# A change to a kernel

A Trainium2 kernel in raw Bass. Each change is traced through the code before it is run; then its result is given, and at the end why.

## The inputs

From the reference program:

~~~python
kernel_name = 'mk_seq_preln_d1_jaxref_r2_7df2fe'
_drawn_inputs = setup_inputs
def setup_inputs(seed: int=0):
    np.random.seed(seed)
    _w = jnp.asarray
    def _L0_attn_setup():
        import jax, jax.numpy as jnp
        import numpy as np
        from jax import lax
        N_EMBD = 512
        N_HEAD = 16
        HEAD_DIM = N_EMBD // N_HEAD
        EPS = 1e-06
        B, T = (4, 1024)
        def _feature_map(x):
            return jax.nn.elu(x) + 1.0
        key = jax.random.key(seed)
        ks = jax.random.split(key, 5)
        scale = 1.0 / np.sqrt(N_EMBD)
        return {'x': jax.random.normal(ks[0], (B, T, N_EMBD), jnp.float32), 'W_attn': jax.random.normal(ks[1], (N_EMBD, 3 * N_EMBD), jnp.float32) * scale, 'b_attn': jax.random.normal(ks[2], (3 * N_EMBD,), jnp.float32) * 0.01, 'W_proj': jax.random.normal(ks[3], (N_EMBD, N_EMBD), jnp.float32) * scale, 'b_proj': jax.random.normal(ks[4], (N_EMBD,), jnp.float32) * 0.01}
    _L0_attn_in = _L0_attn_setup()
    def _L0_ffn_setup():
        import jax, jax.numpy as jnp
        import numpy as np
        FP8_MAX = 448.0
        SCALE = 1.0
        _FP8_DTYPE = getattr(jnp, 'float8_e4m3fn', jnp.float16)
        def quantize_e4m3(t, scale):
            return jnp.clip(t / scale, -FP8_MAX, FP8_MAX).astype(_FP8_DTYPE)
        key = jax.random.key(seed)
        kx, kw = jax.random.split(key)
        B, N, C, F = (8, 2048, 512, 512)
        x = jax.random.normal(kx, (B, N, C), dtype=jnp.float32)
        weight = jax.random.normal(kw, (F, C), dtype=jnp.float32) * 0.02
        bias = jnp.zeros((F,), dtype=jnp.float32)
        return {'x': x, 'weight': weight, 'bias': bias}
    _L0_ffn_in = _L0_ffn_setup()
    _d = {'L0_attn_x': _L0_attn_in['x'], 'L0_attn_W_attn': _L0_attn_in['W_attn'], 'L0_attn_b_attn': _L0_attn_in['b_attn'], 'L0_attn_W_proj': _L0_attn_in['W_proj'], 'L0_attn_b_proj': _L0_attn_in['b_proj'], 'L0_ffn_weight': _L0_ffn_in['weight'], 'L0_ffn_bias': _L0_ffn_in['bias']}
    _x0 = _d['L0_attn_x']
    _d['L0_attn_x'] = jax.random.normal(jax.random.fold_in(jax.random.key(seed), 1), (8, 1024, 512), dtype=_x0.dtype)
    del _x0
    return _d
def setup_inputs(seed=0):
    import zlib
    import numpy as np
    out = dict(_drawn_inputs(seed))
    spreads = {'L0_ffn_bias': (0.0, 0.1)}
    factors = {'L0_attn_b_attn': 4.521, 'L0_attn_b_proj': 4.684}
    for name, (base, spread) in spreads.items():
        noise = np.random.default_rng([zlib.crc32(name.encode()), seed]).standard_normal(out[name].shape)
        drawn = base * np.exp(spread * noise) if base else spread * noise
        out[name] = jnp.asarray(drawn.astype(out[name].dtype))
    for name, factor in factors.items():
        out[name] = (out[name] * factor).astype(out[name].dtype)
    return out
~~~

## The kernel

This version passes the check below. Parts that the changes do not touch are left out, as marked.

~~~python
from contextlib import ExitStack
import concourse.bass as bass
from concourse import mybir
ALU = mybir.AluOpType
ACT = mybir.ActivationFunctionType
AX = mybir.AxisListType
F32 = mybir.dt.float32
F32R = mybir.dt.float32r
F16 = mybir.dt.float16
BF16 = mybir.dt.bfloat16
F8 = mybir.dt.float8e4
I32 = mybir.dt.int32
D = 512
B = 8
T = 1024
P = 128
NT = B * T // P
NB = NT // 4
PER = T // P
LN_EPS = 1e-5
DEN_EPS = 1e-6
NX = 14
NR = 3
ORDER = (0, 4, 1, 5, 2, 6, 3, 7, 8, 9, 10, 11)
ORDER_0 = (0, 1, 2, 3, 4, 5, 6, 7, 8, 9, 10, 11)
FEATURES = (0, 4, 1, 5, 2, 6, 3, 7)
FEATURES_0 = (0, 1, 2, 3, 4, 5, 6, 7)
XB_ORDER = (*(m for n in range(8) for m in (n + 8, n)), *range(16, NT))
# ... lines 29 to 48 left out
    def wait_ge(self, sem, value):
        if self.seen.get(sem.name, 0) < value:
            self.e.wait_ge(sem, value)
            self.seen[sem.name] = value
def build(nc, x_d, wa_d, ba_d, wp_d, bp_d, wf_d, bf_d, out_d):
    ctx = ExitStack()
    with ctx:
        def sb(name, shape, dt):
            return ctx.enter_context(nc.sbuf_tensor(name, shape, dt))
        def psum(name):
            return ctx.enter_context(nc.psum_tensor(name, [P, 512], F32))
        def sem(name):
            return ctx.enter_context(nc.semaphore(f"s_{name}"))
# ... lines 62 to 66 left out
        ktok = sb("ktok", [P, 2, D], F32)
# ... lines 68 to 76 left out
        x2 = sb("x2", [P, 2, D], F32)
        x28 = sb("x28", [P, D], F8)
        x2b = sb("x2b", [P, 2, D], BF16)
        x2t = sb("x2t", [P, 2, 4, P], BF16)
        o16 = sb("o16", [P, 2, D], F16)
        wh = sb("wh", [P, 4, 3 * D], F16)
        wl = sb("wl", [P, 4, 3 * D], F16)
        wph = sb("wph", [P, 4, D], F16)
        wpl = sb("wpl", [P, 4, D], F16)
# ... lines 86 to 93 left out
        bv = sb("bv", [P, D], F32)
# ... lines 95 to 99 left out
        wm = sb("wm", [P, 36], F32)
        R = [psum(f"R{i}") for i in range(NR)]
        S = [psum(f"S{i}") for i in range(4)]
        Y = psum("Y")
        xth, xtl = xt[:, 0:4, :], xt[:, 4:8, :]
        UN = [wm[:, 7 * i + 4:7 * i + 5] for i in range(4)]
        UP = [wm[:, 7 * i + 5:7 * i + 6] for i in range(4)]
        UN_V, UN_P = wm[:, 33:34], wm[:, 34:35]
        raw = qkv[1][:, :, :].rearrange("p a n -> p (a n)").rearrange("p (k n) -> p k n", k=4)
        raw_p = xs[:, NX - 4:NX, :]
        xt0 = sm[:, :, :].rearrange("p a n -> p (a n)").bitcast(F16).rearrange("p (k n) -> p k n", k=8)
        w_f = rden[1][:, :, :]
        w_b = rden[1][:, 0:2, :].rearrange("p a n -> p (a n)").bitcast(BF16).rearrange("p (k n) -> p k n", k=4)
        w_lo = x2[:, 0, :].bitcast(F8).rearrange("p (k n) -> p k n", k=4)
        w_hi = x2[:, 1, :].bitcast(F8).rearrange("p (k n) -> p k n", k=4)
        s_x = [sem(f"xi{i}") for i in range(NX)]
        s_out = [sem(f"xo{i}") for i in range(NX)]
        s_wa = [sem(f"wa{i}") for i in range(3)]
        s_wf, s_wp, s_bqk, s_bva, s_bias = sem("wf"), sem("wp"), sem("bqk"), sem("bva"), sem("bias")
        s_wft = sem("wft")
        s_xt = [sem(f"xt{t}") for t in range(4)]
        s_x2t = [sem(f"x2t{i}") for i in range(2)]
        s_t1, s_qkv, s_den, s_lent, s_score = sem("t1"), sem("qkv"), sem("den"), sem("lent"), sem("score")
        s_ktr, s_delta, s_av, s_proj = sem("ktr"), sem("delta"), sem("av"), sem("proj")
        s_ffn, s_t2, s_most = sem("ffn"), sem("t2"), sem("most")
        s_xth, s_wh, s_relu, s_whi = sem("xth"), sem("wh"), sem("relu"), sem("whi")
        s_xhi, s_ktok, s_dene = sem("xhi"), sem("ktok"), sem("dene")
        s_top16, s_mid16, s_rden = sem("top16"), sem("mid16"), sem("rden")
        s_scopy, s_wph, s_x28, s_x2b = sem("scopy"), sem("wph"), sem("x28"), sem("x2b")
        s_yh, s_o16 = sem("yh"), sem("o16")
        s_bn1, s_var1, s_bn2, s_var2 = sem("bn1"), sem("var1"), sem("bn2"), sem("var2")
        s_peak, s_all, s_range, s_up = sem("peak"), sem("all"), sem("range"), sem("up")
        s_xtl = sem("xtl")
        s_wl, s_wfd, s_phi, s_vs, s_bv = sem("wl"), sem("wfd"), sem("phi"), sem("vs"), sem("bv")
        s_xlo, s_v, s_scan, s_carry = sem("xlo"), sem("v"), sem("scan"), sem("carry")
        s_wpl, s_dinv, s_rest, s_third, s_less = sem("wpl"), sem("dinv"), sem("rest"), sem("third"), sem("less")
        s_smd, s_state, s_y, s_x1, s_res = sem("smd"), sem("state"), sem("y"), sem("x1"), sem("res")
        s_ident, s_causal, s_pick, s_zeros, s_half = sem("ident"), sem("causal"), sem("pick"), sem("zeros"), sem("half")
        s_rs1, s_xn, s_rs2, s_x2, s_xb, s_x1b = sem("rs1"), sem("xn"), sem("rs2"), sem("x2"), sem("xb"), sem("x1b")
        s_qc = sem("qc")
        s_sel, s_yl, s_lend, s_part = sem("sel"), sem("yl"), sem("lend"), sem("part")
        bank = {}
        def four(t):
            return t.rearrange("p (g m) -> p g m", g=4)
# ... lines 144 to 154 left out
        def _(e):
# ... lines 156 to 165 left out
            def matmul(out, a, b, start, stop):
                return e.matmul(out, a, b, start=start, stop=stop, skip_group_check=True)
            def transposes(out, ins):
                for i, a in enumerate(ins):
                    last = e.transpose(out[:, i * P:(i + 1) * P], a, ident[:, :])
                return last
            def t1(m):
                out = take(("t1", m), s_xtl, m + 1)
                pe.wait_ge(s_ident, 2)
                pe.wait_ge(s_xn, m + 1)
                transposes(out, [xn[:, m % 2, k * P:(k + 1) * P] for k in range(4)]).then_inc(s_t1, 1)
            def most(i):
                out = take(("most", i), s_all, i + 1)
                pe.wait_ge(s_ident, 2)
                pe.wait_ge(s_peak, i + 1)
                matmul(out[:, 0:P], wm[:, 7 * i:7 * i + 1].broadcast_to([P, P]), ident[:, :], True, True).then_inc(s_most, 1)
            def proj_qkv(j, i):
                t = i - 8
                xh, xl = (xth, xtl) if j else (xt0[:, 0:4, :], xt0[:, 4:8, :])
                if i < 8:
                    out = take(("qkv", j, i), s_relu, phi_count(j, i))
# ... lines 187 to 212 left out
            def den(j):
                out = take(("den", j), s_dene, j + 1)
                pe.wait_ge(s_pick, 5)
                pe.wait_ge(s_qc, 4 * j + 4)
                for g in range(4):
                    mm = matmul(out[32 * g:32 * g + 32, :], pick[:, :, :].rearrange("p s h -> p (s h)"), cum[:, g, :],
                                True, True)
                mm.then_inc(s_den, 1)
            def lend_out(j, groups):
                for g in groups:
                    out = take(("lent", 4 * j + g), s_rden, 4 * j + g + 1)
                    pe.wait_ge(s_lend, 4)
                    pe.wait_ge(s_third, j + 1)
                    matmul(out[:, :], lend[:, g, :], inverse(j)[2], True, True).then_inc(s_lent, 1)
            def k_tokens(n):
                src, j, c, cols = parts(n)
                if n % PER == PER - 1:
                    return
                if n >= 2:
                    pe.wait_ge(s_y, n - 1)
                for g in range(4):
                    pe.wait_ge(s_phi, phi_count(j, 4 + g))
                transposes(Y, [src[:, 4 + g, cols] for g in range(4)]).then_inc(s_ktr, 1)
            def scores(n):
                src, j, c, cols = parts(n)
                for g in range(4):
                    pe.wait_ge(s_phi, phi_count(j, g))
                    pe.wait_ge(s_phi, phi_count(j, 4 + g))
                    for h in range(4):
                        rows = slice(32 * h, 32 * h + 32)
                        if n and g == 0:
                            if h < dve_heads(n - 1):
                                pe.wait_ge(s_smd, masked_dve(n - 1, h))
                            else:
                                pe.wait_ge(s_scopy, masked_act(n - 1, h))
                        mm = e.matmul(S[h][:, g * P:(g + 1) * P], src[rows, 4 + g, cols], src[rows, g, cols],
                                      start=True, stop=True)
                        if g == 3:
                            mm.then_inc(s_score, 1)
            def update(n):
# ... lines 253 to 255 left out
                out = take(("delta", n), s_state, state_count(n))
                pe.wait_ge(s_ktok, state_count(n))
                pe.wait_ge(s_v, n + 1)
                for g in range(4):
# ... lines 260 to 264 left out
            def values(n):
                src, j, c, cols = parts(n)
                first = n % PER == 0
                if n:
                    pe.wait_ge(s_y, n)
                if n + 1 < NT and (n + 1) % PER != PER - 1:
                    pe.wait_ge(s_ktok, state_count(n + 1))
                if not first:
                    pe.wait_ge(s_state, state_count(n - 1))
                    for g in range(4):
                        matmul(Y[:, g * P:(g + 1) * P], state[:, n % 2, g * P:(g + 1) * P], src[:, g, cols],
                               g == 0, False)
                pe.wait_ge(s_v, n + 1)
                for g in range(4):
                    for h in range(4):
                        if h < dve_heads(n):
                            pe.wait_ge(s_smd, masked_dve(n, h))
                        else:
                            pe.wait_ge(s_sel, masked_act(n, h))
                        col = (4 * g + h) * 32
                        mm = matmul(Y[32 * h:32 * h + 32, g * P:(g + 1) * P], src[:, 8 + c, col:col + 32],
                                    sm[:, h, g * P:(g + 1) * P], first and g == 0, True)
                mm.then_inc(s_av, 1)
            def proj(n):
                out = take(("proj", n), s_x1, n + 1)
                pe.wait_ge(s_wpl, 1)
                pe.wait_ge(s_yh, n + 1)
                for i, (b, g) in enumerate([(b, g) for b in (wph, wpl) for g in range(4)]):
                    matmul(out[:, :], yh[:, n % 2, g * P:(g + 1) * P], b[:, g, :], i == 0, False)
                pe.wait_ge(s_yl, n + 1)
                for g in range(4):
                    mm = matmul(out[:, :], yl[:, n % 2, g * P:(g + 1) * P], wph[:, g, :], False, g == 3)
                mm.then_inc(s_proj, 1)
            def t2(n):
                if n >= NT - 2:
                    out = take(("t2", n), s_x28, n + 1)
                    pe.wait_ge(s_x2, n + 1)
                    transposes(out, [x2[:, n % 2, k * P:(k + 1) * P] for k in range(4)]).then_inc(s_t2, 1)
            def ffn(n):
                out = take(("ffn", n), s_o16, n + 1)
# ... lines 305 to 311 left out
                mm.then_inc(s_ffn, 1)
            def ahead(j, s):
                if j < NB:
                    proj_qkv(j, ORDER[s])
                    if s == 10:
                        den(j)
            for m in range(3):
                t1(m)
            most(0)
            t1(3)
            for i in range(12):
                proj_qkv(0, i)
                if i in (0, 2):
                    most(1 if i == 0 else 2)
            k_tokens(0)
            den(0)
            most(3)
            for n in range(NT + 2):
                j, c = divmod(n, 4)
                if n < NT:
                    scores(n)
                    ahead(j + 1, 3 * c)
                    if j + 1 == NB:
                        proj(n - 1)
                    ahead(j + 1, 3 * c + 1)
                    if c == 0:
                        lend_out(j, (0, 1))
                if n == NT:
                    proj(NT - 1)
                if n >= 2:
                    t2(n - 2)
                if n < NT:
                    if n + 1 < NT:
                        k_tokens(n + 1)
                    ahead(j + 1, 3 * c + 2)
                    if c == 0:
                        lend_out(j, (2, 3))
                    values(n)
                    update(n)
                if 1 <= n < NT and j + 1 < NB:
                    proj(n - 1)
                if n >= 2:
                    ffn(n - 2)
        @block.scalar
        def _(e):
            act = Engine(e)
            def copy(out, in_, **more):
                return e.activation(out, in_, ACT.Copy, **more)
            def phi(j, i):
                dst = qkv[j % 2]
                u = phi_count(j, i) - 1
                act.wait_ge(s_qkv, qkv_count(j, i))
                act.wait_ge(s_bqk, 16)
                if j >= 2:
                    act.wait_ge(s_av, 4 * j - 4)
                    act.wait_ge(s_qc, 4 * (j - 2) + i % 4 + 1)
                elif j:
                    act.wait_ge(s_wl, 6)
                e.activation(dst[:, i, :], bank["qkv", j, i][:, :], ACT.Exp, scale=UN[i // 4], bias=bqk[:, i:i + 1])
                if u >= 2:
                    act.wait_ge(s_phi, u - 1)
                e.activation(rel[:, u % 2, :], bank["qkv", j, i][:, :], ACT.Relu, scale=UN[i // 4],
                             bias=bqk[:, i:i + 1]).then_inc(s_relu, 1)
            def attn_weight(i):
                cols = slice(i * 256, (i + 1) * 256)
                act.wait_ge(s_up, i // 2 + 1)
                copy(wh[:, :, cols], raw[:, :, cols], scale=UP[i // 2]).then_inc(s_wh, 1)
            def proj_weight():
                act.wait_ge(s_up, 4)
                copy(wph[:, :, :], raw_p, scale=UP[3]).then_inc(s_wph, 1)
            def ffn_half():
                act.wait_ge(s_wfd, 1)
                copy(w_hi, w_f, scale=0.5, saturate=False).then_inc(s_whi, 1)
            def ln1_parts(m):
                act.wait_ge(s_xn, m + 1)
                if m >= 8:
                    act.wait_ge(s_xt[m % 4], 16 * (m // 4 - 1))
                copy(xnhl[:, m % 4, 0, :], xn[:, m % 2, :]).then_inc(s_xhi, 1)
            def den(j):
                act.wait_ge(s_den, j + 1)
                if j >= 2:
                    act.wait_ge(s_y, 4 * j - 4)
                elif j:
                    act.wait_ge(s_wft, 64)
                copy(inverse(j)[0], bank["den", j][:, :], bias=DEN_EPS).then_inc(s_dene, 1)
            def den_top(j):
                act.wait_ge(s_dinv, j + 1)
                copy(inverse(j)[1], inverse(j)[0]).then_inc(s_top16, 1)
            def den_middle(j):
                act.wait_ge(s_rest, j + 1)
                copy(inverse(j)[1], inverse(j)[0]).then_inc(s_mid16, 1)
            def lend_out(j, groups):
                for g in groups:
                    act.wait_ge(s_lent, 4 * j + g + 1)
                    copy(rden[j % 2][:, g, :], bank["lent", 4 * j + g][:, :]).then_inc(s_rden, 1)
            def k_tokens(n):
                if n % PER == PER - 1:
                    return
                act.wait_ge(s_ktr, state_count(n))
                if n >= 2 and (n - 2) % PER != PER - 1:
                    act.wait_ge(s_delta, state_count(n - 2))
                copy(ktok[:, n % 2, :], Y[:, :]).then_inc(s_ktok, 1)
            def scores(n):
                for h in range(dve_heads(n), 4):
                    act.wait_ge(s_score, 4 * n + h + 1)
                    if n:
                        act.wait_ge(s_av, n)
                    else:
                        act.wait_ge(s_qkv, 12)
                    copy(sm[:, h, :], S[h][:, :]).then_inc(s_scopy, 1)
            def t2(n):
# ... lines 423 to 432 left out
                if n:
                    act.wait_ge(s_x2b, n)
                copy(x28[:, :], x2[:, i, :], saturate=False).then_inc(s_x28, 1)
                act.wait_ge(s_x28, n + 1)
                if n >= 2:
                    act.wait_ge(s_x2t[i], 16 * (n // 2))
                copy(x2b[:, i, :], x28[:, :]).then_inc(s_x2b, 1)
            def values(n):
                act.wait_ge(s_y, n + 1)
                if n >= 2:
                    act.wait_ge(s_proj, n - 1)
                copy(yh[:, n % 2, :], y[:, :]).then_inc(s_yh, 1)
            def ffn(n):
                act.wait_ge(s_ffn, n + 1)
                if n >= 2:
                    act.wait_ge(s_res, n - 1)
                copy(o16[:, n % 2, :], bank["ffn", n][:, :]).then_inc(s_o16, 1)
            def ahead(j, s):
                if j < NB:
                    if s < 8:
                        phi(j, ORDER[s])
                    if s == 10:
                        den(j)
            for m in range(4):
                act.wait_ge(s_t1, m + 1)
                copy(xt0[:, 0:4, m * P:(m + 1) * P], four(bank["t1", m][:, :])).then_inc(s_xth, 1)
            attn_weight(0)
            attn_weight(1)
            phi(0, 0)
            attn_weight(2)
            attn_weight(3)
            phi(0, 1)
            phi(0, 2)
            attn_weight(4)
            ln1_parts(4)
            phi(0, 3)
            attn_weight(5)
            ln1_parts(5)
            phi(0, 4)
            ln1_parts(6)
            phi(0, 5)
            ln1_parts(7)
            phi(0, 6)
            phi(0, 7)
            k_tokens(0)
            den(0)
            den_top(0)
            den_middle(0)
            for n in range(NT + 2):
                j, c = divmod(n, 4)
                if n < NT:
                    scores(n)
                    ahead(j + 1, 3 * c)
                    if n + 8 < NT:
                        ln1_parts(n + 8)
                    if n == 0:
                        proj_weight()
                    ahead(j + 1, 3 * c + 1)
                    if c == 0:
                        lend_out(j, (0, 1))
                if n + 1 < NT:
                    k_tokens(n + 1)
                if n >= 2:
                    t2(n - 2)
                if n < NT:
                    ahead(j + 1, 3 * c + 2)
                    if c == 0:
                        lend_out(j, (2, 3))
                    if n == 0:
                        ffn_half()
                    if c == 3 and j + 1 < NB:
                        den_top(j + 1)
                    values(n)
                if n >= 2:
                    ffn(n - 2)
                if c == 3 and j + 1 < NB:
                    den_middle(j + 1)
        @block.vector
        def _(e):
            dve = Engine(e)
            def stats(src, row, s_bn, s_var, n):
                e.bn_stats(row[:, 0:6], src).then_inc(s_bn, 1)
                dve.wait_ge(s_bn, 2 * n + 1)
                e.bn_aggr(row[:, 6:8], row[:, 0:6]).then_inc(s_bn, 1)
                dve.wait_ge(s_bn, 2 * n + 2)
                e.tensor_scalar(row[:, 9:10], row[:, 7:8], LN_EPS, None, ALU.add).then_inc(s_var, 1)
            def ln1(m):
                dve.wait_ge(s_x[m % NX], 16 * (m // NX + 1))
                if m >= 4:
                    dve.wait_ge(s_xn, m - 3)
                stats(xs[:, m % NX, :], st1[:, m % 4, :], s_bn1, s_var1, m)
            def ln1_parts(m):
                dve.wait_ge(s_xhi, m - 3)
                if m >= 8:
                    dve.wait_ge(s_xt[m % 4], 16 * (m // 4 - 1))
                e.tensor_tensor(xnhl[:, m % 4, 1, :], xn[:, m % 2, :], xnhl[:, m % 4, 0, :],
                                ALU.subtract).then_inc(s_xlo, 1)
            def phi(j, i):
                u = phi_count(j, i)
                dve.wait_ge(s_relu, u)
                e.scalar_tensor_tensor(qkv[j % 2][:, i, :], qkv[j % 2][:, i, :], 1.0, rel[:, (u - 1) % 2, :],
                                       ALU.min, ALU.add).then_inc(s_phi, 1)
            def v_out(j, t):
                dve.wait_ge(s_qkv, qkv_count(j, 8 + t))
                dve.wait_ge(s_bv, 1)
                if j >= 2:
                    dve.wait_ge(s_av, 4 * j - 4)
                e.scalar_tensor_tensor(qkv[j % 2][:, 8 + t, :], bank["qkv", j, 8 + t][:, :], UN_V, bv[:, :],
                                       ALU.mult, ALU.add).then_inc(s_v, 1)
            def denominators(j, g):
                u = 4 * j + g
                k = qkv[j % 2][:, 4 + g, :]
                c = cum[:, g, :]
                dve.wait_ge(s_phi, phi_count(j, 4 + g))
                if j:
                    dve.wait_ge(s_den, j)
                if j % 2:
                    dve.wait_ge(s_carry, 4 * (j // 2) + g + 1)
                    e.tensor_tensor_scan(c, k, k, carry[:, g:g + 1], ALU.add, ALU.bypass).then_inc(s_scan, 1)
                else:
                    e.tensor_tensor_scan(c, k, k, 0.0, ALU.add, ALU.bypass).then_inc(s_scan, 1)
                    dve.wait_ge(s_scan, u + 1)
                    e.tensor_copy(carry[:, g:g + 1], c[:, D - 1:D]).then_inc(s_carry, 1)
            def invert(j):
                dve.wait_ge(s_dene, j + 1)
                inv = inverse(j)[0]
                e.reciprocal(inv, inv).then_inc(s_dinv, 1)
            def den_rest(j):
                inv, top, _ = inverse(j)
                dve.wait_ge(s_less, 2)
                dve.wait_ge(s_top16, j + 1)
                e.scalar_tensor_tensor(inv, top, less[:, 2:3], inv, ALU.mult, ALU.add).then_inc(s_rest, 1)
            def den_third(j):
                rest, mid, three = inverse(j)
                dve.wait_ge(s_mid16, j + 1)
                e.scalar_tensor_tensor(three, mid, less[:, 3:4], rest, ALU.mult, ALU.add).then_inc(s_third, 1)
            def scores(n):
                for h in range(dve_heads(n)):
                    dve.wait_ge(s_score, 4 * n + h + 1)
                    dve.wait_ge(s_causal, 2)
                    if n:
                        dve.wait_ge(s_av, n)
                    else:
                        dve.wait_ge(s_qkv, 12)
                    e.tensor_tensor(four(sm[:, h, :]), four(S[h][:, :]), over(causal[:, :]),
                                    ALU.mult).then_inc(s_smd, 1)
# ... lines 579 to 597 left out
            def values(n):
                j, c = divmod(n, 4)
                dve.wait_ge(s_av, n + 1)
                dve.wait_ge(s_rden, 4 * j + 4)
                if n:
                    dve.wait_ge(s_yl, n)
                    dve.wait_ge(s_yh, n)
                e.tensor_tensor(four(y[:, :]), four(Y[:, :]), rden[j % 2][:, :, c * P:(c + 1) * P],
                                ALU.mult).then_inc(s_y, 1)
            def proj(n):
                x = xs[:, n % NX, :]
                dve.wait_ge(s_proj, n + 1)
                dve.wait_ge(s_xb, xb_count(n))
                e.scalar_tensor_tensor(x, bank["proj", n][:, :], UN_P, x, ALU.mult, ALU.add).then_inc(s_x1, 1)
                dve.wait_ge(s_x1, n + 1)
                if n >= 4:
                    dve.wait_ge(s_x2, n - 3)
                stats(x, st2[:, n % 4, :], s_bn2, s_var2, n)
            def ffn(n):
                x = xs[:, n % NX, :]
                dve.wait_ge(s_o16, n + 1)
                dve.wait_ge(s_x1b, n + 1)
                e.tensor_tensor(x, o16[:, n % 2, :], x, ALU.add).then_inc(s_res, 1)
            def ahead(j, s):
                if j < NB:
                    if s < 8:
                        phi(j, ORDER[s])
                    else:
                        v_out(j, s - 8)
                    if s in (2, 4, 6, 8):
                        denominators(j, (s - 2) // 2)
            def peak(src, dst, axes):
                return e.tensor_reduce(dst, src, axes, ALU.max, apply_absolute_value=True)
            def pow2(dst, src):
                return e.tensor_scalar(dst.bitcast(I32), src.bitcast(I32), 0x7F800000, None, ALU.bitwise_and)
            def scale(i):
                at = 7 * i
                dve.wait_ge(s_most, i + 1)
                e.tensor_reduce(wm[:, at + 1:at + 2], bank["most", i][:, 0:P], AX.X, ALU.max).then_inc(s_all, 1)
                dve.wait_ge(s_all, i + 1)
                e.tensor_scalar(wm[:, at + 2:at + 3], wm[:, at + 1:at + 2], 2.0 ** -80, 2.0 ** 80,
                                ALU.max, ALU.min).then_inc(s_range, 1)
                dve.wait_ge(s_range, 3 * i + 1)
                pow2(wm[:, at + 3:at + 4], wm[:, at + 2:at + 3]).then_inc(s_range, 1)
                dve.wait_ge(s_range, 3 * i + 2)
                e.tensor_scalar(wm[:, at + 4:at + 5], wm[:, at + 3:at + 4], 2.0 ** -13, None,
                                ALU.mult).then_inc(s_range, 1)
                dve.wait_ge(s_range, 3 * i + 3)
                e.reciprocal(wm[:, at + 5:at + 6], wm[:, at + 4:at + 5]).then_inc(s_up, 1)
            def attn_peak(i):
                dve.wait_ge(s_wa[i], 16)
                peak(raw[:, :, i * D:(i + 1) * D], wm[:, 7 * i:7 * i + 1], AX.XY).then_inc(s_peak, 1)
            def t1_parts(m):
                cols = slice(m * P, (m + 1) * P)
                dve.wait_ge(s_xth, m + 1)
                e.tensor_tensor(xt0[:, 4:8, cols], four(bank["t1", m][:, :]), xt0[:, 0:4, cols],
                                ALU.subtract).then_inc(s_xtl, 1)
            def attn_weight(i):
                cols = slice(i * 256, (i + 1) * 256)
                dve.wait_ge(s_wh, i + 1)
                e.scalar_tensor_tensor(wl[:, :, cols], raw[:, :, cols], UP[i // 2], wh[:, :, cols],
                                       ALU.mult, ALU.subtract).then_inc(s_wl, 1)
            def v_scale():
                dve.wait_ge(s_bva, 16)
                dve.wait_ge(s_up, 3)
                peak(bv[:, :], wm[:, 28:29], AX.X).then_inc(s_vs, 1)
                dve.wait_ge(s_vs, 1)
                e.scalar_tensor_tensor(wm[:, 29:30], wm[:, 17:18], 2.0 * D, wm[:, 28:29],
                                       ALU.mult, ALU.add).then_inc(s_vs, 1)
                dve.wait_ge(s_vs, 2)
                pow2(wm[:, 30:31], wm[:, 29:30]).then_inc(s_vs, 1)
                dve.wait_ge(s_vs, 3)
                e.tensor_scalar(wm[:, 31:32], wm[:, 30:31], 2.0 ** -14, None, ALU.mult).then_inc(s_vs, 1)
                dve.wait_ge(s_vs, 4)
                e.reciprocal(wm[:, 32:33], wm[:, 31:32]).then_inc(s_vs, 1)
                dve.wait_ge(s_vs, 5)
                e.tensor_tensor(UN_V, UN[2], wm[:, 32:33], ALU.mult)
                e.tensor_scalar(bv[:, :], bv[:, :], wm[:, 32:33], None, ALU.mult).then_inc(s_bv, 1)
            def proj_peak():
                dve.wait_ge(s_wp, 16)
                peak(raw_p, wm[:, 21:22], AX.XY).then_inc(s_peak, 1)
            def proj_scale():
                scale(3)
                dve.wait_ge(s_up, 4)
                e.tensor_tensor(UN_P, UN[3], wm[:, 31:32], ALU.mult)
            def proj_weight():
                dve.wait_ge(s_wph, 1)
                e.scalar_tensor_tensor(wpl[:, :, :], raw_p, UP[3], wph[:, :, :],
                                       ALU.mult, ALU.subtract).then_inc(s_wpl, 1)
            def ffn_low():
                dve.wait_ge(s_wf, 16)
                e.tensor_scalar(w_f, w_f, 448.0, -448.0, ALU.min, ALU.max).then_inc(s_wfd, 1)
                dve.wait_ge(s_wfd, 1)
                e.tensor_scalar(w_lo, w_f, 240.0, -240.0, ALU.min, ALU.max, saturate=False).then_inc(s_wfd, 1)
            def ffn_high():
                dve.wait_ge(s_whi, 1)
                dve.wait_ge(s_wfd, 2)
                e.scalar_tensor_tensor(w_hi, w_hi, 2.0, w_lo, ALU.mult, ALU.subtract, saturate=False).then_inc(s_wfd, 1)
                dve.wait_ge(s_wfd, 3)
                e.tensor_scalar(w_hi, w_hi, 1.5 * 2.0 ** 23, -1.5 * 2.0 ** 23, ALU.add, ALU.add,
                                saturate=False).then_inc(s_wfd, 1)
                dve.wait_ge(s_wfd, 4)
                e.tensor_tensor(w_b, w_hi, w_lo, ALU.add).then_inc(s_wfd, 1)
            def parts_less():
                dve.wait_ge(s_part, 3)
                e.tensor_reduce(less[:, 0:2], part[:, :, :], AX.X, ALU.add).then_inc(s_less, 1)
                dve.wait_ge(s_less, 1)
                e.tensor_scalar(less[:, 2:3], less[:, 0:1], -1.0, None, ALU.add)
                e.scalar_tensor_tensor(less[:, 3:4], less[:, 0:1], -1.0, less[:, 1:2], ALU.add, ALU.add).then_inc(s_less, 1)
            for m in range(4):
                ln1(m)
            attn_peak(0)
            t1_parts(0)
            t1_parts(1)
            scale(0)
            t1_parts(2)
            t1_parts(3)
            attn_weight(0)
            attn_weight(1)
            attn_peak(1)
            ln1(4)
            scale(1)
            attn_weight(2)
            phi(0, 0)
            ln1(5)
            attn_weight(3)
            phi(0, 1)
            attn_peak(2)
            phi(0, 2)
            scale(2)
            ln1(6)
            ln1_parts(4)
            phi(0, 3)
            attn_weight(4)
            ln1_parts(5)
            ln1(7)
            phi(0, 4)
            attn_weight(5)
            ln1_parts(6)
            phi(0, 5)
            v_scale()
            ln1_parts(7)
            phi(0, 6)
            phi(0, 7)
            for g in range(4):
                denominators(0, g)
                v_out(0, g)
            parts_less()
            proj_peak()
            invert(0)
            den_rest(0)
            proj_scale()
            den_third(0)
            for n in range(NT + 2):
                j, c = divmod(n, 4)
                if n < NT:
                    if n + 8 < NT:
                        ln1(n + 8)
                    scores(n)
                    ahead(j + 1, 3 * c)
                    if j + 1 == NB:
                        proj(n - 1)
                    if n + 8 < NT:
                        ln1_parts(n + 8)
                    if n == 0:
                        ffn_low()
                    ahead(j + 1, 3 * c + 1)
                    if n == 0:
                        proj_weight()
                if n == NT:
                    proj(NT - 1)
                if n < NT:
                    if c == 3 and j + 1 < NB:
                        invert(j + 1)
                    ahead(j + 1, 3 * c + 2)
                    if n == 0:
                        ffn_high()
                    values(n)
                    update(n)
                    if c == 3 and j + 1 < NB:
                        den_rest(j + 1)
                if 1 <= n < NT and j + 1 < NB:
                    proj(n - 1)
                if n >= 2:
                    ffn(n - 2)
                if c == 3 and j + 1 < NB:
                    den_third(j + 1)
        @block.gpsimd
        def _(e):
            pool = Engine(e)
            def norm(dst, src, row, s_rs, s_done, n):
                e.tensor_tensor(row[:, 10:11], row[:, 9:10], half[:, :], ALU.pow).then_inc(s_rs, 1)
                pool.wait_ge(s_rs, n + 1)
                return e.tensor_scalar(dst, src, row[:, 6:7], row[:, 10:11], ALU.subtract, ALU.mult).then_inc(s_done, 1)
            def ln1(m):
                pool.wait_ge(s_var1, m + 1)
                pool.wait_ge(s_half, 1)
                if 2 <= m < 6:
                    pool.wait_ge(s_t1, m - 1)
                elif m >= 6:
                    pool.wait_ge(s_xlo, m - 5)
                norm(xn[:, m % 2, :], xs[:, m % NX, :], st1[:, m % 4, :], s_rs1, s_xn, m)
            def add_bp(m):
                x = xs[:, m % NX, :]
                pool.wait_ge(s_xn, m + 1)
                pool.wait_ge(s_bias, 32)
                e.tensor_tensor(x, x, bp[:, :], ALU.add).then_inc(s_xb, 1)
            def denominators(j, g):
                u = 4 * j + g
                c = cum[:, g, :]
                if j % 2:
                    pool.wait_ge(s_scan, u + 1)
                else:
                    pool.wait_ge(s_carry, 4 * (j // 2) + g + 1)
                pool.wait_ge(s_phi, phi_count(j, g))
                e.tensor_tensor(c, c, qkv[j % 2][:, g, :], ALU.mult).then_inc(s_qc, 1)
            def scores(n):
                for h in range(dve_heads(n), 4):
                    pool.wait_ge(s_scopy, masked_act(n, h))
                    e.affine_select(out=four(sm[:, h, :]), in_=four(sm[:, h, :]), compare_op=ALU.is_ge, fill=0.0,
                                    base=0, pattern=[[0, 4], [1, P]], channel_multiplier=-1).then_inc(s_sel, 1)
            def values(n):
                pool.wait_ge(s_yh, n + 1)
                if n >= 2:
                    pool.wait_ge(s_proj, n - 1)
                e.tensor_tensor(yl[:, n % 2, :], y[:, :], yh[:, n % 2, :], ALU.subtract).then_inc(s_yl, 1)
            def proj(n):
                x = xs[:, n % NX, :]
                pool.wait_ge(s_var2, n + 1)
                if n >= 2:
                    pool.wait_ge(s_x28, n - 1)
                norm(x2[:, n % 2, :], x, st2[:, n % 4, :], s_rs2, s_x2, n)
                pool.wait_ge(s_x2, n + 1)
                e.tensor_tensor(x, x, bf[:, :], ALU.add).then_inc(s_x1b, 1)
            def after(j, s):
                if j < NB and s in (2, 4, 6, 8):
                    denominators(j, (s - 2) // 2)
# ... lines 835 to 865 left out
            for g in range(4):
                denominators(0, g)
            for n in range(NT + 1):
                j, c = divmod(n, 4)
                if n < NT:
                    if n + 8 < NT:
                        ln1(n + 8)
                        add_bp(n + 8)
                    scores(n)
                    after(j + 1, 3 * c)
                    if j + 1 == NB:
                        proj(n - 1)
                    if n < 8:
                        add_bp(n)
                    after(j + 1, 3 * c + 1)
                if n == NT:
                    proj(NT - 1)
# ... lines 883 to 888 left out
        def _(e):
            sp = Engine(e)
            def load_x(m):
                if m >= NX:
                    sp.wait_ge(s_out[m % NX], 16 * (m // NX))
                elif m >= NX - 4:
                    sp.wait_ge(s_wpl, 1)
                e.dma_start(xs[:, m % NX, :], x_d[m * P:(m + 1) * P, :]).then_inc(s_x[m % NX], 16)
            def t1(m):
                j, t = divmod(m, 4)
                sp.wait_ge(s_xlo, m - 3)
                if j >= 2:
                    sp.wait_ge(s_qkv, qkv_count(j - 1, 8 + t))
                e.dma_start(xt[:, :, t * P:(t + 1) * P], xnhl[:, t, :, :].rearrange("p a n -> p (a n)"),
                            transpose=True).then_inc(s_xt[t], 16)
            def t2(n):
                if n < NT - 2:
                    sp.wait_ge(s_x2b, n + 1)
                    if n >= 2:
                        sp.wait_ge(s_ffn, n - 1)
                    e.dma_start(x2t[:, n % 2, :, :], x2b[:, n % 2, :], transpose=True).then_inc(s_x2t[n % 2], 16)
            def attn_weight(i):
                cols = slice(i * D, (i + 1) * D)
                e.dma_start(raw[:, :, cols], wa_d[:, cols].rearrange("(k p) n -> p k n", p=P)).then_inc(s_wa[i], 16)
            for m in range(4):
                load_x(m)
            attn_weight(0)
            attn_weight(1)
            e.dma_start(bqk[:, :], ba_d[0:2 * D].rearrange("(i p) -> p i", p=P),
                        allow_slow_non_contiguous=True).then_inc(s_bqk, 16)
            load_x(4)
            load_x(5)
            attn_weight(2)
            e.dma_start(bv[:, :], ba_d[2 * D:3 * D].partition_broadcast(P)).then_inc(s_bva, 16)
            load_x(6)
            load_x(7)
            e.dma_start(raw_p, wp_d.rearrange("(k p) n -> p k n", p=P)).then_inc(s_wp, 16)
            load_x(8)
            load_x(9)
# ... lines 928 to 932 left out
            for n in range(NT + 2):
# ... lines 934 to 939 left out
                    t2(n - 2)
                if last:
                    t1(4 * j + 10)
                    t1(4 * j + 11)
                if n + 10 < NT:
                    load_x(n + 10)
                if n == 0:
                    sp.wait_ge(s_wfd, 5)
                    for f in range(4):
                        e.dma_start(wft[:, :, f * P:(f + 1) * P], w_b[:, f, :], transpose=True).then_inc(s_wft, 16)
                if n >= 2:
                    m = n - 2
                    sp.wait_ge(s_res, m + 1)
# ... lines 953 to 955 left out
_INS = ["L0_attn_x", "L0_attn_W_attn", "L0_attn_b_attn", "L0_attn_W_proj", "L0_attn_b_proj", "L0_ffn_weight",
        "L0_ffn_bias"]
def kernel(**inputs):
# ... lines 959 to 963 left out
    for name in _INS:
# ... lines 965 to 968 left out
        args.append(nc.dram_tensor(f"in_{name}", a.shape, mybir.dt.from_np(a.dtype), kind="ExternalInput").ap())
    args.append(nc.dram_tensor("out_0", (B * T, D), F32, kind="ExternalOutput").ap())
# ... lines 971 to 974 left out
~~~

## The check

Each version is built for the chip and then run in the instruction-level simulator with its race detector on. The run must end, and the outputs must be finite and agree with the reference within bounds. A version can fail by a data race, a semaphore race, a deadlock, NaN or inf, wrong values, a read of memory that it has not written, or a refusal by the build. The simulator fills memory that was never written with NaN and refuses most reads of bytes that still belong to an earlier tile. The race detector takes semaphore waits and drains, with what follows from them, as order. Queue order serves between TensorE's matmuls and transposes, except in the row-tile case below; on another engine it does not order a compute instruction's write after an earlier compute instruction's read, whatever the distance. It also counts as data races, when nothing orders them, two engines on one PSUM bank and 32-partition quadrant, reads included; two matmuls from different row tiles of one tiling mode into one bank and quadrant; and two Pool instructions in which different Q7 cores both read or both write the same 16 partitions, the cores being counted from each operand's start partition. A wait on an engine's compute instruction covers its earlier compute instructions. Most reads of SBUF or PSUM bytes last written under another tensor's name are refused, padding included.

## Change 1, to the kernel above

~~~diff
--- before.py
+++ after.py
@@ -110,8 +110,8 @@
         xt0 = sm[:, :, :].rearrange("p a n -> p (a n)").bitcast(F16).rearrange("p (k n) -> p k n", k=8)
         w_f = rden[1][:, :, :]
         w_b = rden[1][:, 0:2, :].rearrange("p a n -> p (a n)").bitcast(BF16).rearrange("p (k n) -> p k n", k=4)
-        w_lo = x2[:, 0, :].bitcast(F8).rearrange("p (k n) -> p k n", k=4)
-        w_hi = x2[:, 1, :].bitcast(F8).rearrange("p (k n) -> p k n", k=4)
+        w_lo = o16[:, :, :].rearrange("p a n -> p (a n)").bitcast(F8).rearrange("p (k n) -> p k n", k=4)
+        w_hi = x2b[:, :, :].rearrange("p a n -> p (a n)").bitcast(F8).rearrange("p (k n) -> p k n", k=4)
         s_x = [sem(f"xi{i}") for i in range(NX)]
         s_out = [sem(f"xo{i}") for i in range(NX)]
         s_wa = [sem(f"wa{i}") for i in range(3)]
@@ -123,12 +123,12 @@
         s_ktr, s_delta, s_av, s_proj = sem("ktr"), sem("delta"), sem("av"), sem("proj")
         s_ffn, s_t2, s_most = sem("ffn"), sem("t2"), sem("most")
         s_xth, s_wh, s_relu, s_whi = sem("xth"), sem("wh"), sem("relu"), sem("whi")
-        s_xhi, s_ktok, s_dene = sem("xhi"), sem("ktok"), sem("dene")
+        s_xhi, s_ktok, s_dene, s_size = sem("xhi"), sem("ktok"), sem("dene"), sem("size")
         s_top16, s_mid16, s_rden = sem("top16"), sem("mid16"), sem("rden")
         s_scopy, s_wph, s_x28, s_x2b = sem("scopy"), sem("wph"), sem("x28"), sem("x2b")
         s_yh, s_o16 = sem("yh"), sem("o16")
         s_bn1, s_var1, s_bn2, s_var2 = sem("bn1"), sem("var1"), sem("bn2"), sem("var2")
-        s_peak, s_all, s_range, s_up = sem("peak"), sem("all"), sem("range"), sem("up")
+        s_all, s_range, s_up = sem("all"), sem("range"), sem("up")
         s_xtl = sem("xtl")
         s_wl, s_wfd, s_phi, s_vs, s_bv = sem("wl"), sem("wfd"), sem("phi"), sem("vs"), sem("bv")
         s_xlo, s_v, s_scan, s_carry = sem("xlo"), sem("v"), sem("scan"), sem("carry")
@@ -177,7 +177,7 @@
             def most(i):
                 out = take(("most", i), s_all, i + 1)
                 pe.wait_ge(s_ident, 2)
-                pe.wait_ge(s_peak, i + 1)
+                pe.wait_ge(s_size, i + 1)
                 matmul(out[:, 0:P], wm[:, 7 * i:7 * i + 1].broadcast_to([P, P]), ident[:, :], True, True).then_inc(s_most, 1)
             def proj_qkv(j, i):
                 t = i - 8
@@ -230,6 +230,8 @@
                     return
                 if n >= 2:
                     pe.wait_ge(s_y, n - 1)
+                elif n:
+                    pe.wait_ge(s_ktok, 1)
                 for g in range(4):
                     pe.wait_ge(s_phi, phi_count(j, 4 + g))
                 transposes(Y, [src[:, 4 + g, cols] for g in range(4)]).then_inc(s_ktr, 1)
@@ -315,17 +317,15 @@
                     proj_qkv(j, ORDER[s])
                     if s == 10:
                         den(j)
-            for m in range(3):
+            for m in range(4):
                 t1(m)
             most(0)
-            t1(3)
             for i in range(12):
                 proj_qkv(0, i)
-                if i in (0, 2):
-                    most(1 if i == 0 else 2)
+                if i in (0, 4, 10):
+                    most((0, 4, 10).index(i) + 1)
             k_tokens(0)
             den(0)
-            most(3)
             for n in range(NT + 2):
                 j, c = divmod(n, 4)
                 if n < NT:
@@ -334,7 +334,7 @@
                     if j + 1 == NB:
                         proj(n - 1)
                     ahead(j + 1, 3 * c + 1)
-                    if c == 0:
+                    if c == 0 and j:
                         lend_out(j, (0, 1))
                 if n == NT:
                     proj(NT - 1)
@@ -344,6 +344,8 @@
                     if n + 1 < NT:
                         k_tokens(n + 1)
                     ahead(j + 1, 3 * c + 2)
+                    if n == 0:
+                        lend_out(0, (0, 1))
                     if c == 0:
                         lend_out(j, (2, 3))
                     values(n)
@@ -372,6 +374,14 @@
                     act.wait_ge(s_phi, u - 1)
                 e.activation(rel[:, u % 2, :], bank["qkv", j, i][:, :], ACT.Relu, scale=UN[i // 4],
                              bias=bqk[:, i:i + 1]).then_inc(s_relu, 1)
+            def attn_size(i):
+                cols = slice(i * D, (i + 1) * D)
+                act.wait_ge(s_wa[i], 16)
+                e.activation(wl[:, :, cols].bitcast(BF16), raw[:, :, cols], ACT.Abs,
+                             accum_out=wm[:, 7 * i:7 * i + 1]).then_inc(s_size, 1)
+            def proj_size():
+                act.wait_ge(s_wp, 16)
+                e.activation(wpl[:, :, :].bitcast(BF16), raw_p, ACT.Abs, accum_out=wm[:, 21:22]).then_inc(s_size, 1)
             def attn_weight(i):
                 cols = slice(i * 256, (i + 1) * 256)
                 act.wait_ge(s_up, i // 2 + 1)
@@ -436,6 +446,8 @@
                 act.wait_ge(s_x28, n + 1)
                 if n >= 2:
                     act.wait_ge(s_x2t[i], 16 * (n // 2))
+                else:
+                    act.wait_ge(s_wfd, 5)
                 copy(x2b[:, i, :], x28[:, :]).then_inc(s_x2b, 1)
             def values(n):
                 act.wait_ge(s_y, n + 1)
@@ -453,26 +465,34 @@
                         phi(j, ORDER[s])
                     if s == 10:
                         den(j)
-            for m in range(4):
+            def t1(m):
                 act.wait_ge(s_t1, m + 1)
                 copy(xt0[:, 0:4, m * P:(m + 1) * P], four(bank["t1", m][:, :])).then_inc(s_xth, 1)
+            t1(0)
+            t1(1)
+            attn_size(0)
+            t1(2)
+            t1(3)
             attn_weight(0)
             attn_weight(1)
+            attn_size(1)
             phi(0, 0)
             attn_weight(2)
             attn_weight(3)
             phi(0, 1)
+            attn_size(2)
             phi(0, 2)
-            attn_weight(4)
             ln1_parts(4)
             phi(0, 3)
-            attn_weight(5)
             ln1_parts(5)
             phi(0, 4)
+            attn_weight(4)
             ln1_parts(6)
             phi(0, 5)
+            attn_weight(5)
             ln1_parts(7)
             phi(0, 6)
+            proj_size()
             phi(0, 7)
             k_tokens(0)
             den(0)
@@ -485,24 +505,26 @@
                     ahead(j + 1, 3 * c)
                     if n + 8 < NT:
                         ln1_parts(n + 8)
-                    if n == 0:
-                        proj_weight()
                     ahead(j + 1, 3 * c + 1)
-                    if c == 0:
+                    if c == 0 and j:
                         lend_out(j, (0, 1))
                 if n + 1 < NT:
                     k_tokens(n + 1)
+                if n == 0:
+                    proj_weight()
                 if n >= 2:
                     t2(n - 2)
                 if n < NT:
                     ahead(j + 1, 3 * c + 2)
+                    if n == 0:
+                        lend_out(0, (0, 1))
                     if c == 0:
                         lend_out(j, (2, 3))
-                    if n == 0:
-                        ffn_half()
                     if c == 3 and j + 1 < NB:
                         den_top(j + 1)
                     values(n)
+                if n == 0:
+                    ffn_half()
                 if n >= 2:
                     ffn(n - 2)
                 if c == 3 and j + 1 < NB:
@@ -626,8 +648,6 @@
                         v_out(j, s - 8)
                     if s in (2, 4, 6, 8):
                         denominators(j, (s - 2) // 2)
-            def peak(src, dst, axes):
-                return e.tensor_reduce(dst, src, axes, ALU.max, apply_absolute_value=True)
             def pow2(dst, src):
                 return e.tensor_scalar(dst.bitcast(I32), src.bitcast(I32), 0x7F800000, None, ALU.bitwise_and)
             def scale(i):
@@ -644,9 +664,6 @@
                                 ALU.mult).then_inc(s_range, 1)
                 dve.wait_ge(s_range, 3 * i + 3)
                 e.reciprocal(wm[:, at + 5:at + 6], wm[:, at + 4:at + 5]).then_inc(s_up, 1)
-            def attn_peak(i):
-                dve.wait_ge(s_wa[i], 16)
-                peak(raw[:, :, i * D:(i + 1) * D], wm[:, 7 * i:7 * i + 1], AX.XY).then_inc(s_peak, 1)
             def t1_parts(m):
                 cols = slice(m * P, (m + 1) * P)
                 dve.wait_ge(s_xth, m + 1)
@@ -660,7 +677,7 @@
             def v_scale():
                 dve.wait_ge(s_bva, 16)
                 dve.wait_ge(s_up, 3)
-                peak(bv[:, :], wm[:, 28:29], AX.X).then_inc(s_vs, 1)
+                e.tensor_reduce(wm[:, 28:29], bv[:, :], AX.X, ALU.max, apply_absolute_value=True).then_inc(s_vs, 1)
                 dve.wait_ge(s_vs, 1)
                 e.scalar_tensor_tensor(wm[:, 29:30], wm[:, 17:18], 2.0 * D, wm[:, 28:29],
                                        ALU.mult, ALU.add).then_inc(s_vs, 1)
@@ -673,9 +690,6 @@
                 dve.wait_ge(s_vs, 5)
                 e.tensor_tensor(UN_V, UN[2], wm[:, 32:33], ALU.mult)
                 e.tensor_scalar(bv[:, :], bv[:, :], wm[:, 32:33], None, ALU.mult).then_inc(s_bv, 1)
-            def proj_peak():
-                dve.wait_ge(s_wp, 16)
-                peak(raw_p, wm[:, 21:22], AX.XY).then_inc(s_peak, 1)
             def proj_scale():
                 scale(3)
                 dve.wait_ge(s_up, 4)
@@ -706,61 +720,60 @@
                 e.scalar_tensor_tensor(less[:, 3:4], less[:, 0:1], -1.0, less[:, 1:2], ALU.add, ALU.add).then_inc(s_less, 1)
             for m in range(4):
                 ln1(m)
-            attn_peak(0)
             t1_parts(0)
             t1_parts(1)
+            parts_less()
             scale(0)
             t1_parts(2)
             t1_parts(3)
             attn_weight(0)
             attn_weight(1)
-            attn_peak(1)
             ln1(4)
             scale(1)
+            ln1(5)
             attn_weight(2)
             phi(0, 0)
-            ln1(5)
             attn_weight(3)
             phi(0, 1)
-            attn_peak(2)
+            ln1(6)
             phi(0, 2)
+            ln1_parts(4)
+            ln1(7)
+            phi(0, 3)
+            ln1_parts(5)
             scale(2)
-            ln1(6)
-            ln1_parts(4)
-            phi(0, 3)
+            phi(0, 4)
+            denominators(0, 0)
             attn_weight(4)
-            ln1_parts(5)
-            ln1(7)
-            phi(0, 4)
-            attn_weight(5)
             ln1_parts(6)
             phi(0, 5)
+            denominators(0, 1)
+            attn_weight(5)
+            ln1_parts(7)
             v_scale()
-            ln1_parts(7)
             phi(0, 6)
+            denominators(0, 2)
             phi(0, 7)
-            for g in range(4):
-                denominators(0, g)
-                v_out(0, g)
-            parts_less()
-            proj_peak()
+            denominators(0, 3)
+            for t in range(4):
+                v_out(0, t)
+            ln1(8)
+            proj_scale()
             invert(0)
             den_rest(0)
-            proj_scale()
-            den_third(0)
             for n in range(NT + 2):
                 j, c = divmod(n, 4)
                 if n < NT:
-                    if n + 8 < NT:
+                    if n and n + 8 < NT:
                         ln1(n + 8)
                     scores(n)
+                    if n == 0:
+                        den_third(0)
                     ahead(j + 1, 3 * c)
                     if j + 1 == NB:
                         proj(n - 1)
                     if n + 8 < NT:
                         ln1_parts(n + 8)
-                    if n == 0:
-                        ffn_low()
                     ahead(j + 1, 3 * c + 1)
                     if n == 0:
                         proj_weight()
@@ -770,10 +783,12 @@
                     if c == 3 and j + 1 < NB:
                         invert(j + 1)
                     ahead(j + 1, 3 * c + 2)
-                    if n == 0:
-                        ffn_high()
                     values(n)
                     update(n)
+                    if n == 0:
+                        ffn_low()
+                    if n == 1:
+                        ffn_high()
                     if c == 3 and j + 1 < NB:
                         den_rest(j + 1)
                 if 1 <= n < NT and j + 1 < NB:
@@ -870,9 +885,10 @@
                 if n < NT:
                     if n + 8 < NT:
                         ln1(n + 8)
-                        add_bp(n + 8)
                     scores(n)
                     after(j + 1, 3 * c)
+                    if n + 8 < NT:
+                        add_bp(n + 8)
                     if j + 1 == NB:
                         proj(n - 1)
                     if n < 8:
@@ -943,7 +959,7 @@
                     t1(4 * j + 11)
                 if n + 10 < NT:
                     load_x(n + 10)
-                if n == 0:
+                if n == 1:
                     sp.wait_ge(s_wfd, 5)
                     for f in range(4):
                         e.dma_start(wft[:, :, f * P:(f + 1) * P], w_b[:, f, :], transpose=True).then_inc(s_wft, 16)
~~~

### Trace

1. Hunks in order.
 - `w_lo` and `w_hi` move from the two `x2` slots to all of `o16` and all of `x2b`.
 - `s_size` replaces `s_peak`, and `most(i)` waits on it.
 - PE `k_tokens(1)` gains a wait on `s_ktok` 1.
 - The PE prologue becomes t1 0..3, `most(0)`, then `most(1..3)` after projections 0, 4 and 10. `lend_out(0,(0,1))` moves behind `ahead(1,2)`.
 - ACT gains `attn_size` and `proj_size`: Abs with `accum_out` into `wm[:,7i]`, with throw-away output into `wl` and `wpl`.
 - ACT `t2(0)` and `t2(1)` wait `s_wfd` 5. ACT order changes, including `proj_weight` and `ffn_half`.
 - DVE loses its `peak` calls. `parts_less`, `denominators`, `ln1(8)`, `proj_scale`, `den_third`, `ffn_low` and `ffn_high` move.
 - Pool `add_bp(n+8)` goes behind `after`. The SP `wft` transposes move to n == 1.

2. Sizes. `o16` is [P,2,512] F16, 2048 bytes per partition, hence 2048 F8 elements = 4 x 512. `x2b` in BF16 gives the same. Each view stays under its own tensor's name, `o16` or `x2b`, and no new tensor appears. Shapes agree with `w_f` [P,4,512].

3. Do the throw-away writes race with the real `wl`? `attn_size(i)` writes 512 columns. DVE `attn_weight(2i)` and `(2i+1)` write those columns after `dve.wait_ge(s_wh, i + 1)`, and ACT issues those `s_wh` copies after `attn_size(i)` for i = 0, 1, 2. A wait on an engine's compute instruction covers its earlier compute instructions, so this is ordered. `wpl` is the same through `s_wph`, since `proj_size` precedes ACT `proj_weight`. The element size of `wl` and BF16 is 2 bytes in both cases.

4. Removed waits: `attn_peak` held `s_wa[i]` and `proj_peak` held `s_wp` for DVE. ACT now waits on both in the size functions, before its own copies of `raw`, and DVE reads `raw` only behind `s_wh` or `s_wph`. Overwrites of `raw`: phi of block 1 waits `s_wl` 6, which DVE reaches through `s_wh` 6, covering `attn_size`. `load_x(10)` waits `s_wpl` 1, which lies behind `s_wph`.

5. Does a sum in place of a maximum break the scales? Weights are normal with sigma 0.044. A partition sums 2048 absolute values, mean 0.035, about 72. The power of two is 64, so UP = 2^13/64 = 128. The largest weight, near 0.22, becomes about 28, safe in fp16. The fp16 residual is about 0.002 with subnormal spacing 6e-8, against typical weights near 4.5: error about 1e-8. For `v_scale`: 64 x 1024 plus the small bias maximum gives 65536, times 2^-14 is 4, so V is scaled by 0.25. `UN_V`, `bv` and `UN_P` all carry that factor consistently. `y` near 0.008 has residual spacing 6e-8, about 1e-7 absolute once unscaled. Values stay finite and close. The Trainium skill (ScalarE activation tables) says the accumulator output adds the fp32 results along the free dim, and its ScalarE page lists abs as a filler function in every set.

6. Prologue ring, three R banks in turn (taking `take` as rotating; its body is left out): t1 0,1,2 on R0-R2; t1(3) R0 needs `s_xtl` 1; most0 R1 needs `s_xtl` 2; q0 R2 needs 3; most1 R0 needs 4; q1 R1 needs `s_all` 1; q2 R2 relu 1; q3 R0 `s_all` 2; q4 R1 relu 2; most2 R2 relu 3; q5 R0 relu 4; q6 R1 relu 5; q7 R2 `s_all` 3; q8 R0 relu 6; q9 R1 relu 7; q10 R2 relu 8; most3 R0 `s_v` 1; q11 R1 `s_v` 2; den R2 `s_v` 3.
 DVE supplies these: t1_parts 0 and 1 precede `scale(0)`; t1_parts 2 and 3 precede `scale(1)`; phi 0..3 precede `scale(2)`, while most2 needs only relu 3 and q4, whose weight chunk 2 DVE has finished. `v_out` 0 and 1 precede its need for q11, and `proj_scale` follows all four. ACT `attn_size(2)` precedes phi 2 and waits only on a DMA. No cycle in the printed lines.

7. `parts_less` now precedes `scale(0)` and waits `s_part` 3. Would Pool produce it in time? The producing lines (835 to 865) are left out. Pool `ln1(4)` needs `s_var1` 5, which DVE now issues after `parts_less`, so a part produced behind Pool `ln1(4)` would stop everything. The printed lines do not show it; it remains an open risk.

8. `ln1(8)` before the loop: `load_x(8)` has no wait, and `s_xn` 5 comes from Pool `ln1(4)`. Pool `ln1(8)` then needs `s_var1` 9 and `s_xlo` 3; both are available.

9. Iteration n = 0. PE: scores, q(1,0) R0 after `s_all` 4, q(1,4) R1 `s_v` 4, k_tokens(1), q(1,1) R2 `s_dene` 1, lent 0 R0, lent 1 R1, lent 2 R2, lent 3 R0 after `s_rden` 1. ACT runs phi(1,0), phi(1,4), k_tokens(1), proj_weight, phi(1,1), then lend_out, the same order. DVE runs `den_third(0)` after scores; its `s_mid16` 1 comes from ACT before the loop. ACT phi(1,1) waits `s_phi` 9, met by DVE phi(1,0). This advances.
 Could k_tokens(1) overwrite `Y` early, now that `s_third` no longer precedes it? The added `pe.wait_ge(s_ktok, 1)` orders it after ACT's read of `Y`.

10. FFN weights. DVE `ffn_low` ends n = 0; ACT `ffn_half`, after `values(0)`, waits `s_wfd` 1. DVE reaches it through values(0), which needs `s_rden` 4, already issued by ACT, and update(0), partly hidden. `ffn_high` at n = 1 waits `s_whi` 1 and steps 3, 4, 5; the `w_b` write over `w_f` is behind both readers. SP at n = 1 waits 5. Does DVE in n = 1 need an SP transfer behind that wait? `ln1(9)` uses a load already issued, and `ln1_parts(9)` needs `s_xt[1]` 16, from t1(5), which the loop (starting at 4j+8 or later) cannot issue, so it precedes the loop. No cycle.

11. New aliases against later writers. `x2b`: ACT `t2(0)` and `t2(1)` write slots 0 and 1 after `act.wait_ge(s_wfd, 5)`, the last DVE use of `w_hi`. `o16`: ACT `ffn(0)` at n = 2 follows that same wait in `t2(0)`, so it also has `w_lo` finished. `rden[1]`: den(1) at n = 3 waits `s_wft` 64. Old alias `x2`: Pool `proj(0)` merely has fewer conflicts.

12. Pool `add_bp(n+8)` behind `after(j+1, 3c)`: the order 8, 0, 9, 1 of `XB_ORDER` holds, since `add_bp(n)` still follows. At c = 2 `after` waits on DVE `denominators` of the same iteration, which does not depend on that `add_bp`; DVE `proj` uses counts issued earlier.

13. Weighing. No printed line yields a race, a wrong value or a cycle. The riskiest new access is ACT's overwrite of `x2b` and `o16` where the FFN parts lived, closed by `act.wait_ge(s_wfd, 5)`. The remaining doubt is the hidden place of the `s_part` producer, which would give a deadlock. The forecast is that the version passes.

Verdict before the run: it passes the check (chance of passing: 80 in 100).

### Result

The version passed the check.

## Why change 1 passed

A near version failed with a data race:

~~~text
PsumBankConflict: PSUM bank conflict (core 0): PE WRITE(Y) and the earlier Activation READ(Y) both use PSUM bank 7, partitions 0-31, and nothing orders them: the earlier instruction is Activation instruction #35 and engine PE is only synchronized with Activation instructions through #34.
Prior Instruction I-8385 : ACT Activation wait:S[s_ktr]>=1 out=[dt.float32@ktok_set:[[1024, 128], [1, 512]]] in=[dt.float32@Y_set:[[512, 128], [1, 512]], 0, 1, 0] func=ActivationFunctionType.Copy  update:S[s_ktok]++1
[cut]
~~~

From that version to this one:

~~~diff
--- before.py
+++ after.py
@@ -231,4 +231,6 @@
                 if n >= 2:
                     pe.wait_ge(s_y, n - 1)
+                elif n:
+                    pe.wait_ge(s_ktok, 1)
                 for g in range(4):
                     pe.wait_ge(s_phi, phi_count(j, 4 + g))
~~~

The easiest place to break was bank Y. PE's `k_tokens(1)` transposes into Y while ACT's `copy(ktok[:, n % 2, :], Y[:, :])` for n = 0 may still be reading it.

Before the change, PE issued `lend_out(0, (0, 1))` ahead of `k_tokens(1)`, and its `pe.wait_ge(s_third, j + 1)` covered the read. DVE's `den_third(0)` waits `s_mid16`, which ACT's `den_middle(0)` increments after `k_tokens(0)`. The change moves that call behind `k_tokens(1)`.

`s_all` 4 no longer helps either: `proj_scale()` now precedes `invert(0)`. What remains, such as `s_phi`, reaches only ACT's prologue before the copy: 4 t1 copies, 3 + 1 size passes, 6 weight copies, 16 phi activations and 4 `ln1_parts`, 34 in all. The near version's message says exactly this: PE is synchronized through #34, and #35 is the Y copy that increments `s_ktok`.

`elif n: pe.wait_ge(s_ktok, 1)` restores the order. The rule is stated in the message and by the Trainium skill's PSUM page: two engines on one bank and quadrant must be ordered, reads included. That page also reports a `PSUM_COLLISION` error on the chip; for this near version that was not run.

The trace in hindsight. The forecast was right. Step 9 decided it: it asked whether `k_tokens(1)` could overwrite Y "now that `s_third` no longer precedes it" and closed that with the added `s_ktok` wait, the very line the near version lacks. Step 5 has one false figure: a residual of about 0.002 is not subnormal in fp16, and the spacing there is about 1e-6, not 6e-8, so the error against 4.5 is about 1e-7 rather than 1e-8. That is still small, and the verdict does not turn on it. 

Step 13 names the `x2b` and `o16` reuse as riskiest; its closing line `act.wait_ge(s_wfd, 5)` holds, but the near run points to Y.

Step 7's doubt about the `s_part` producer, in left-out lines, is settled by the pass: no deadlock. Steps 6 and 9 rest on `take` rotating the R banks, and step 10 partly on the hidden `update` and SP lines; the pass contradicts none of them.

To carry over. When a change moves a PE call that carries a semaphore wait behind another PE write, list what that wait covered transitively, such as an ACT read of a shared PSUM bank, and check that a wait before the earlier write still covers it.
